# Four-layer modulated transformer with softmax and linear attention, FFNs and mixture-of-experts

A Trainium2 kernel in Tile, and a series of changes to it. Each change is traced through the code, then its result is given.

Two sequences of 1024 tokens by 128 channels stay in SBUF as `x[b]` and pass through four attention and feed-forward layers. Python generators emit the code: `weave` interleaves the `attend` of one unit, `stream` (the `prep` of later units, paced by `steps` and `LEAD`) and the background generator `bg`. TensorE writes score, projection and accumulator tiles in the PSUM pools, ScalarE and VectorE evacuate them, GpSimd adds up the layer-2 exponentials for the softmax denominators and SP issues the DMAs. Tiles rotate through tagged slots, such as 22 for `h2`, 20 for `f4` and 3 for `psA`, granted in the order in which the code first writes them. Dependencies are derived from overlapping tile accesses, with `chain` adding order among some matmuls.

## The inputs

The reference program's inputs, by name, type and shape:

~~~text
L0_attn_query: float32 [2, 1024, 128]
L0_attn_Wq: float32 [128, 128]
L0_attn_Wk: float32 [128, 128]
L0_attn_Wv: float32 [128, 128]
L0_attn_Wo: float32 [128, 128]
L0_attn_lambda_q1: float32 [4]
L0_attn_lambda_k1: float32 [4]
L0_attn_lambda_q2: float32 [4]
L0_attn_lambda_k2: float32 [4]
L0_attn_subln_w: float32 [8]
L0_ffn_W1: float32 [512, 128]
L0_ffn_b1: float32 [512]
L0_ffn_W2: float32 [128, 512]
L0_ffn_b2: float32 [128]
L0_ffn_scale: float32 []
L0_c: float32 [2, 128]
L0_wmod: float32 [128, 768]
L1_attn_wq_w: float32 [128, 128]
L1_attn_wq_b: float32 [128]
L1_attn_wk_w: float32 [128, 128]
L1_attn_wk_b: float32 [128]
L1_attn_wv_w: float32 [128, 128]
L1_attn_wv_b: float32 [128]
L1_attn_wo_w: float32 [128, 128]
L1_attn_wo_b: float32 [128]
L1_ffn_W_r: float32 [128, 128]
L1_ffn_W_k: float32 [128, 128]
L1_ffn_W_v: float32 [128, 128]
L1_ffn_mu_r: float32 [128]
L1_ffn_mu_k: float32 [128]
L1_c: float32 [2, 128]
L1_wmod: float32 [128, 768]
L2_attn_w_kv_down: float32 [128, 128]
L2_attn_w_kv_up: float32 [128, 2048]
L2_attn_w_q: float32 [128, 1024]
L2_attn_w_out: float32 [1024, 128]
L2_ffn_router_w: float32 [64, 128]
L2_ffn_e_bias: float32 [64]
L2_ffn_gate_w: float32 [64, 128, 64]
L2_ffn_up_w: float32 [64, 128, 64]
L2_ffn_down_w: float32 [64, 64, 128]
L2_ffn_sh_gate_w: float32 [128, 256]
L2_ffn_sh_up_w: float32 [128, 256]
L2_ffn_sh_down_w: float32 [256, 128]
L2_c: float32 [2, 128]
L2_wmod: float32 [128, 768]
L3_attn_Wq: float32 [128, 128]
L3_attn_Wk: float32 [128, 128]
L3_attn_Wv: float32 [128, 128]
L3_attn_Wo: float32 [128, 128]
L3_attn_norm_const: float32 [1, 16, 1, 1]
L3_ffn_W1: float32 [512, 128]
L3_ffn_b1: float32 [512]
L3_ffn_W2: float32 [128, 512]
L3_ffn_b2: float32 [128]
L3_ffn_scale: float32 []
L3_c: float32 [2, 128]
L3_wmod: float32 [128, 768]
~~~

## The kernel

This version passes the check below. Parts that the changes do not touch are left out, as marked.

~~~python
import math
from contextlib import ExitStack
import numpy as np
import concourse.bass as bass
import concourse.tile as tile
from concourse import bass_utils, mybir
from concourse.masks import make_identity
F32 = mybir.dt.float32
BF = mybir.dt.bfloat16
F16 = mybir.dt.float16
I32 = mybir.dt.int32
AF = mybir.ActivationFunctionType
ALU = mybir.AluOpType
AX = mybir.AxisListType
NOSYNC = mybir.DependencyInfo(mybir.DependencyClass.NoSync, mybir.DependencyReason.DATA)
NB = 2
T = 1024
C = 128
NT = T // 128
LAMBDA_INIT = float(0.8 - 0.6 * np.exp(-0.3 * 12))
NEG = -1.0e30
NP2 = 34
LEAD = (0.3, 0.3, 0.15)
class Net:
    def __init__(self, ctx, tc, ins, out, stop=99):
        self.tc, self.nc, self.I, self.out, self.stop = tc, tc.nc, ins, out, stop
        P = lambda name, bufs, **k: ctx.enter_context(tc.tile_pool(name=name, bufs=bufs, **k))
        self.cp = P("const", 1)
        self.wk = P("work", 1)
        self.psA = P("psA", 3, space=bass.MemoryType.PSUM)
        self.psV = P("psV", 2, space=bass.MemoryType.PSUM)
        self.psS = P("psS", 3, space=bass.MemoryType.PSUM)
        self.dr = P("dr", 2, space=bass.MemoryType.DRAM)
        self.n = 0
    def uid(self, s):
        self.n += 1
        return f"{s}_{self.n}"
    def const(self, shape, dt=F32, tag="c"):
        name = self.uid(tag)
        return self.cp.tile(shape, dt, tag=name, name=name)
    def work(self, shape, dt, tag, bufs=2):
        return self.wk.tile(shape, dt, tag=tag, name=self.uid(tag), bufs=bufs)
    def f4(self, shape=None, dt=F32):
        return self.work(shape or [128, T], dt, "f4", 20)
    def f2(self, shape=None, dt=F32):
        return self.work(shape or [128, 512], dt, "f2", 6)
    def rsm(self, shape, dt=F32):
        return self.work(shape, dt, "rs", 5)
    def rtile(self, shape):
        return self.work(shape, F32, "rt", 4)
    def h2(self, dt=BF):
        return self.work([128, T], dt, "h2", 22)
    def A(self, dt=F32, n=512):
        return self.psA.tile([128, n], dt, tag="A", name=self.uid("A"))
    def S(self, dt=F32, n=512):
        return self.psS.tile([128, n], dt, tag="S", name=self.uid("S"))
    def V(self):
        return self.psV.tile([128, 512], F32, tag="V", name=self.uid("V"))
    def load(self, name, shape=None, dt=F32):
        ap = self.I[name]
        t = self.const(list(shape or ap.shape), dt, tag=name)
        self.nc.sync.dma_start(t, ap)
        return t
    def load_bc(self, name, parts=128):
        ap = self.I[name]
        n = ap.shape[-1]
        t = self.const([parts, n], F32, tag=name)
        self.nc.sync.dma_start(t, ap.to_broadcast([parts, n]))
        return t
    def mm(self, *a, **k):
        return self.nc.tensor.matmul(*a, **k)
    def chain(self, instrs):
        for p, q in zip(instrs, instrs[1:]):
            self.tc.add_manual_dep(q.ins, p.ins.name, NOSYNC, reason="order")
    def weave(self, *gens):
        live = [[g, n, 0, lim] for g, n, lim in gens]
        while live:
            e = min(live, key=lambda e: (e[2] + 0.5) / e[1])
            if e[3] is not None and e[2] >= e[3]:
                live.remove(e)
                continue
            try:
                next(e[0])
                e[2] += 1
            except StopIteration:
                live.remove(e)
    @staticmethod
    def run(gen):
        for _ in gen:
            pass
    def rsqrt(self, out, v, shape, tag, eps=None, mul=None, floor=None):
        nc = self.nc
        def mk(dt, k):
            return self.rsm(shape, dt) if shape[1] > 64 else self.work(shape, dt, tag + k, 2)
        w = mk(F32, "w")
        if floor is not None:
            nc.vector.tensor_scalar(w, v, floor, None, ALU.max)
        else:
            nc.vector.tensor_scalar(w, v, 1.0 if mul is None else mul, eps, ALU.mult, ALU.add)
        u = mk(F32, "u")
        nc.vector.tensor_scalar(u, w, -0.5, None, ALU.mult)
# ... lines 102 to 162 left out
    def ln(self, b, l, which):
        nc, x = self.nc, self.x[b]
        ms = self.modS[l]
        shift, scale = ms[:, 2 * which, b:b + 1], ms[:, 2 * which + 1, b:b + 1]
        st = self.work([128, NT, 6], F32, "lnst")
        mv = self.work([128, NT, 2], F32, "lnmv")
        for t in range(NT):
            nc.vector.bn_stats(st[:, t, :], x[:, t, :])
            nc.vector.bn_aggr(mv[:, t, :], st[:, t, :])
        yield
        rs = self.work([128, NT], F32, "lnrs")
        self.rsqrt(rs, mv[:, :, 1], [128, NT], "lnq", eps=1e-5)
        hT = self.f4()
        for h in range(2):
            a = self.S()
            for i in range(4):
                t = 4 * h + i
                xn = self.work([128, C], F32, "xn", 3)
                nc.vector.tensor_scalar(xn, x[:, t, :], mv[:, t, 0:1], rs[:, t:t + 1], ALU.subtract, ALU.mult)
                nc.tensor.transpose(a[:, i * 128:i * 128 + 128], xn, self.ident)
            if h == 0:
                nc.scalar.activation(hT[:, 0:512], a, AF.Identity, bias=shift, scale=scale)
            else:
                nc.vector.tensor_scalar(hT[:, 512:1024], a, scale, shift, ALU.mult, ALU.add)
            yield
        return hT
    def add_bias(self, b, l, which, bias_bc):
        nc = self.nc
        bg = self.work([128, 128], F32, "bg")
        nc.gpsimd.tensor_tensor(bg, bias_bc, self.G[l][:, b, which, :], ALU.mult)
        nc.gpsimd.tensor_tensor(self.x[b], self.x[b], bg.unsqueeze(1).to_broadcast([128, NT, 128]), ALU.add)
    def gated(self, w, l, b, which, tag="wg", nrep=1):
        o = self.work([128, nrep, 128], F32, tag)
        g = self.G[l][:, b, which, :]
        self.nc.vector.tensor_tensor(o, w, g.unsqueeze(1).to_broadcast([128, nrep, 128]), ALU.mult)
        return o
    def out_proj(self, b, actT, w):
        nc = self.nc
        n = len(actT)
        xf = self.x[b].rearrange("p t c -> p (t c)")
        for h in range(2):
            a = self.S()
            for i in range(4):
                t = 4 * h + i
                for k in range(n):
                    self.mm(a[:, i * 128:i * 128 + 128], actT[k][:, t * 128:t * 128 + 128], w[:, k, :], start=(k == 0), stop=(k == n - 1))
            s = slice(512 * h, 512 * h + 512)
            nc.vector.tensor_tensor(xf[:, s], xf[:, s], a, ALU.add)
            yield
    def proj_parts3(self, w, hT, bias, scale, nm):
# ... lines 213 to 228 left out
        d = self.dr.tile([3, 128, T], BF, tag="d" + nm, name=self.uid("d" + nm))
# ... lines 230 to 232 left out
    def small_attn(self, b, hT, at, wq, wk, wv, nh, qscale, qb, kb, vb, escale, keymask):
# ... lines 234 to 254 left out
        R = nx + 2 * nh
        Km, Ke = 96 + nx, 96 + R
        mcol = 4 if keymask else 0
        def stack(g, res):
# ... lines 259 to 276 left out
            M = self.work([128, NT * nh, 2], F32, "M", 2)
# ... lines 278 to 286 left out
            MB = self.work([128, NT, R], BF, "MB", 2)
# ... lines 288 to 298 left out
        def attend(G, res):
            heads = heads_of(G, res)
            ev = None
            last = None
            def av(acc, s, P):
                seq = []
                for j in range(4):
                    hv = heads[j][2]
                    seq.append(self.mm(acc[32 * j:32 * j + 32, :], vP[:, s, 9 * hv:9 * hv + 32], P[j // 2][:, j % 2, :], start=(s == 0), stop=(s == NT - 1)))
                self.chain(seq)
            def norm(acc, h):
                ev = self.f2()
                nc.scalar.copy(ev, acc)
                a = self.S()
                for i in range(4):
                    nc.tensor.transpose(a[:, i * 128:i * 128 + 128], ev[:, i * 128:i * 128 + 128], self.ident)
                th = slice(4 * h, 4 * h + 4)
                o = a.rearrange("p (t j d) -> p (t j) d", t=4, j=4)
                rz = self.work([128, 16], F32, "rz", 2)
                nc.vector.reciprocal(rz, o[:, :, 8])
                rzb = rz.unsqueeze(2).to_broadcast([128, 16, 8])
                if nh == 4:
                    rzp = rz.rearrange("p (r two) -> p r two", two=2)
                    nc.vector.tensor_scalar(rzp[:, :, 1], rzp[:, :, 1], self.nlam, None, ALU.mult)
                    n = self.work([128, 16, 8], F32, "on", 2)
                    nc.vector.tensor_tensor(n, o[:, :, 0:8], rzb, ALU.mult)
                    nv = n.rearrange("p (t r two) d -> p t r two d", t=4, two=2)
                    nc.vector.tensor_tensor(at[:, th, 16 * G:16 * G + 16].rearrange("p t (r d) -> p t r d", r=2), nv[:, :, :, 0, :], nv[:, :, :, 1, :], ALU.add)
                else:
                    nc.vector.tensor_tensor(at[:, th, 32 * G:32 * G + 32].rearrange("p t (j d) -> p t j d", j=4), o[:, :, 0:8].rearrange("p (t j) d -> p t j d", j=4), rz.rearrange("p (t j) -> p t j", j=4).unsqueeze(3).to_broadcast([128, 4, 4, 8]), ALU.mult)
            for h in range(2):
                acc = self.V()
                for s in range(NT):
                    P = [self.f4([128, 2, 512]) for _ in range(2)]
# ... lines 333 to 346 left out
        def stacks(G, res):
            for g in range(npg * G, npg * G + npg):
                yield from stack(g, res)
        def heads_of(G, res):
            hs = []
            for i, (qs, kz) in enumerate(res):
                for j in range(nh):
                    h = (npg * G + i) * nh + j
                    hs.append((qs, kz[j], h // 2 if nh == 4 else h))
            return hs
        return stacks, attend
    def attn_out(self, b, at, w):
        nc = self.nc
        aT = self.f4()
        for h in range(2):
            a = self.S()
            for i in range(4):
                nc.tensor.transpose(a[:, i * 128:i * 128 + 128], at[:, 4 * h + i, :], self.ident)
            nc.scalar.copy(aT[:, 512 * h:512 * h + 512], a)
            yield
        yield from self.out_proj(b, [aT], w)
# ... lines 368 to 384 left out
    def a0_pre(self, b, U):
        hT = yield from self.ln(b, 0, 0)
        at = U["at"] = self.f4([128, NT, 128])
        U["fn"] = yield from self.small_attn(b, hT, at, self.w0[:, 0, :], self.w0[:, 1, :], self.w0[:, 2, :], 4, 0.5, None, None, None, 1.0, False)
# ... lines 389 to 402 left out
    def f_setup(self, l):
        p = f"f{l}"
        d = dict(b1=self.load(p + "b1"), b2=self.load_bc(p + "b2"), sc=self.load_bc(p + "sc", 8))
        if l == 0:
            self.mk8 = self.load("mk8")
        setattr(self, p, d)
    def ffn(self, b, l):
        nc = self.nc
        d = getattr(self, f"f{l}")
        hT = yield from self.ln(b, l, 1)
        self.add_bias(b, l, 1, d["b2"])
        a = self.S()
        nc.tensor.transpose(a[0:8, 0:128], hT[:, 1:16:2], self.ident)
        nc.tensor.transpose(a[0:8, 128:256], hT[:, 2:17:2], self.ident)
        ev = self.work([8, 128], F32, "ev", 2)
        od = self.work([8, 128], F32, "od", 2)
        nc.vector.tensor_copy(ev, a[0:8, 0:128])
        nc.vector.tensor_scalar(od, a[0:8, 128:256], d["sc"], None, ALU.mult)
        r1 = self.f2([8, 4, 128])
        nc.vector.tensor_tensor(r1, ev.unsqueeze(1).to_broadcast([8, 4, 128]), self.mk8[:, 0:4].unsqueeze(2).to_broadcast([8, 4, 128]), ALU.mult)
        r2 = self.f2([8, 4, 4, 32])
        evc = ev.rearrange("p (i c) -> p c i", c=4)
        for c in range(4):
            nc.vector.tensor_tensor(r2[:, c], evc[:, c].unsqueeze(1).to_broadcast([8, 4, 32]), self.mk8[:, 4:8].unsqueeze(2).to_broadcast([8, 4, 32]), ALU.mult)
        m1, m2 = self.S(), self.S()
        self.mm(m1, od, r1.rearrange("p r i -> p (r i)"), start=True, stop=True)
        self.mm(m2, od, r2.rearrange("p c r i -> p (c r i)"), start=True, stop=True)
        yield
        w1, w2 = self.rtile([128, 512]), self.rtile([128, 512])
        nc.sync.dma_start(w1, self.I[f"f{l}W1"])
        nc.sync.dma_start(w2, self.I[f"f{l}W2"])
        nc.vector.tensor_tensor(w1, w1, m1, ALU.add)
        nc.vector.tensor_tensor(w2, w2, m2, ALU.add)
        w2g = w2.rearrange("p (c o) -> p c o", c=4)
        nc.vector.tensor_tensor(w2g, w2g, self.G[l][:, b, 1, :].unsqueeze(1).to_broadcast([128, 4, 128]), ALU.mult)
        gT = [self.f4() for _ in range(4)]
        gl = []
        for c in range(4):
            for h in range(2):
                a = self.A()
                self.mm(a, w1[:, c * 128:c * 128 + 128], hT[:, 512 * h:512 * h + 512], start=True, stop=True)
                gl.append(nc.scalar.activation(gT[c][:, 512 * h:512 * h + 512], a, AF.Gelu, bias=d["b1"][:, c:c + 1]))
        self.chain(gl)
        yield
        yield from self.out_proj(b, gT, w2g)
    def a1_setup(self):
        self.w1 = self.load("w1")
        self.b1 = self.load("b1")
        self.bv1 = self.load_bc("bv1")
        self.bo1 = self.load_bc("bo1")
    def a1_pre(self, b, U):
        hT = yield from self.ln(b, 1, 0)
        self.add_bias(b, 1, 0, self.bo1)
        at = U["at"] = self.f4([128, NT, 128])
        U["fn"] = yield from self.small_attn(b, hT, at, self.w1[:, 0, :], self.w1[:, 1, :], self.w1[:, 2, :], 2, 1.0, self.b1[:, 0:1], self.b1[:, 1:2], self.bv1, 8.0 ** -0.5, True)
    def a1_post(self, b, U):
        wo = self.gated(self.w1[:, 3:4, :], 1, b, 0)
        yield from self.attn_out(b, U["at"], wo)
    def f1_setup(self):
        self.wf1 = self.load("wf1")
        self.mu1 = self.load("mu1")
        self.mu1c = self.const([128, 2], F32, tag="mu1c")
        self.nc.vector.tensor_scalar(self.mu1c, self.mu1, -1.0, 1.0, ALU.mult, ALU.add)
    def f1(self, b):
# ... lines 467 to 471 left out
        for i in range(2):
            xm = self.f4()
            tp = self.f4()
            nc.vector.tensor_scalar(tp[:, 1:T], hT[:, 0:T - 1], self.mu1c[:, i:i + 1], None, ALU.mult)
            nc.vector.memset(tp[:, 0:1], 0.0)
            nc.vector.scalar_tensor_tensor(xm, hT, self.mu1[:, i:i + 1], tp, ALU.mult, ALU.add)
            xs.append(xm)
        kT = self.f4()
        for h in range(2):
            c = slice(512 * h, 512 * h + 512)
            a = self.A()
            self.mm(a, self.wf1[:, 1, :], xs[1][:, c], start=True, stop=True)
            rk = self.f2()
            nc.scalar.activation(rk, a, AF.Relu)
            nc.vector.tensor_tensor(kT[:, c], rk, rk, ALU.mult)
        yield
        xf = self.x[b].rearrange("p t c -> p (t c)")
        for h in range(2):
            c = slice(512 * h, 512 * h + 512)
            a = self.A()
            for i in range(4):
                t = 4 * h + i
                self.mm(a[:, i * 128:i * 128 + 128], xs[0][:, t * 128:t * 128 + 128], self.wf1[:, 0, :], start=True, stop=True)
            th = self.f2()
            nc.scalar.activation(th, a, AF.Tanh, scale=0.5)
            a = self.S()
            for i in range(4):
                t = 4 * h + i
                self.mm(a[:, i * 128:i * 128 + 128], kT[:, t * 128:t * 128 + 128], wv[:, 0, :], start=True, stop=True)
            nc.vector.scalar_tensor_tensor(th, th, 1.0, a, ALU.add, ALU.mult)
            nc.vector.tensor_tensor(xf[:, c], xf[:, c], th, ALU.add)
            yield
    def a2_setup(self):
        nc = self.nc
        self.wkd = self.load("wkd")
        o = self.h2(F16)
        nc.gpsimd.memset(o[0:2, :], 1.0)
        self.onesh = self.dr.tile([2, T], F16, tag="onesh", name="onesh", bufs=1)
        nc.sync.dma_start(self.onesh, o[0:2, :])
        cm = self.load("cmask")
        self.cmb = self.const([128, 2, 128], BF, tag="cmb")
        nc.vector.tensor_copy(self.cmb, cm)
    def a2_pre(self, b, U):
        nc = self.nc
        hT = yield from self.ln(b, 2, 0)
        if b == 0:
            self.w2 = [self.f4() for _ in range(4)]
            for i, nm in enumerate(("wku", "wku", "wq2", "wo2")):
                nc.sync.dma_start(self.w2[i], self.I[nm][:, 1024 * i:1024 * i + 1024] if i < 2 else self.I[nm])
        wk, wv, wq = self.w2[:3]
        wo = self.f4([128, 8, 128])
        nc.vector.tensor_tensor(wo, self.w2[3].rearrange("p (k c) -> p k c", k=8), self.G[2][:, b, 0, :].unsqueeze(1).to_broadcast([128, 8, 128]), ALU.mult)
        yield
        lat = self.f4()
        for h in range(2):
            c = slice(512 * h, 512 * h + 512)
            a = self.A()
            self.mm(a, self.wkd, hT[:, c], start=True, stop=True)
            nc.scalar.copy(lat[:, c], a)
        yTs = []
        pend = U["pend"] = []
        def flush():
            while pend:
                pend.pop(0)()
        U["flush"] = flush
        def prep(p, res):
            q1 = [self.h2(F16) for _ in range(2)]
            k1 = [self.h2(F16) for _ in range(2)]
            k2 = [self.h2(F16) for _ in range(2)]
            for h in range(2):
                c = slice(512 * h, 512 * h + 512)
                a = self.A()
                self.mm(a, wq[:, p * 128:p * 128 + 128], hT[:, c], start=True, stop=True)
                for u in range(2):
                    r, ro = slice(64 * u, 64 * u + 64), slice(64 - 64 * u, 128 - 64 * u)
                    nc.scalar.activation(q1[u][r, c], a[r], AF.Copy, scale=0.125)
                    nc.vector.scalar_tensor_tensor(q1[u][ro, c], a[r], 0.125, q1[u][r, c], ALU.mult, ALU.subtract)
                a = self.A()
                self.mm(a, wk[:, p * 128:p * 128 + 128], lat[:, c], start=True, stop=True)
                for u in range(2):
                    r = slice(64 * u, 64 * u + 64)
                    nc.scalar.copy(k1[u][r, c], a[r])
                    nc.vector.tensor_tensor(k2[u][r, c], a[r], k1[u][r, c], ALU.subtract)
                yield
            for u in range(2):
                r, ro = slice(64 * u, 64 * u + 64), slice(64 - 64 * u, 128 - 64 * u)
                nc.sync.dma_start(k1[u][ro], k1[u][r])
                nc.sync.dma_start(k2[u][ro.start + 2:ro.stop], k2[u][r.start + 2:r.stop])
                nc.sync.dma_start(k2[u][ro.start:ro.start + 2], self.onesh)
            yield
            v = self.f4([128, NT, 128])
            vf = v.rearrange("p t c -> p (t c)")
            for h in range(2):
                a = self.A()
                for i in range(4):
                    t = 4 * h + i
                    self.mm(a[:, i * 128:i * 128 + 128], lat[:, t * 128:t * 128 + 128], wv[:, p * 128:p * 128 + 128], start=True, stop=True)
                nc.scalar.copy(vf[:, 512 * h:512 * h + 512], a)
            yield
            M = self.work([128, NT * 2, 2], F32, "M2", 2)
            nc.vector.memset(M[:, 0:8, 1:2], 3.0e38)
            for t in range(NT):
                L = 128 * (t + 1)
                for u in range(2):
                    for o in range(0, L, 512):
                        n = min(512, L - o)
                        d = o + n == L
                        sc = self.S()
                        self.mm(sc[:, 0:n], q1[u][:, t * 128:t * 128 + 128], k1[u][:, o:o + n], start=True, stop=not d)
                        if d:
                            self.mm(sc[:, n - 128:n], self.identb, self.cmb[:, 0, :], start=False, stop=True)
                        nc.vector.tensor_reduce(M[:, 2 * t + u, o // 512:o // 512 + 1], sc[:, 0:n], axis=AX.X, op=ALU.max, negate=True)
                        yield
            q2 = [self.h2(F16) for _ in range(2)]
            for u in range(2):
                nc.sync.dma_start(q2[u], q1[u])
            M1 = self.work([128, NT * 2], F32, "M21", 2)
            nc.vector.tensor_tensor(M1, M[:, :, 0], M[:, :, 1], ALU.min)
            M1 = M1.rearrange("p (t u) -> p t u", u=2)
            MB = self.work([128, NT, 2, 2], F16, "MB2", 2)
            nc.vector.tensor_copy(MB[:, :, :, 0], M1)
            nc.vector.tensor_tensor(MB[:, :, :, 1], M1, MB[:, :, :, 0], ALU.subtract)
            for u in range(2):
                o = 64 - 64 * u
                at = self.S(F16, T)
                for t in range(NT):
                    nc.tensor.transpose(at[o:o + 2, t * 128:t * 128 + 128], MB[:, t, u, :], self.identh)
                nc.scalar.copy(q2[u][o:o + 2, :], at[o:o + 2, :])
            res += [q1, k1, q2, k2, v]
        def attend(p, cur):
            q1, k1, q2, k2, v = cur
            if p % 2 == 0:
                yTs.append([self.f4(), self.f4()])
            yT = yTs[-1]
            last = None
            def av(acc, c, s, P):
                lo = max(128 * s - 512 * c, 0)
                self.chain([self.mm(acc[64 * u:64 * u + 64, lo:], v[:, s, 64 * u:64 * u + 64], P[:, u, lo:], start=(s == 0), stop=(s == 4 * c + 3)) for u in range(2)])
            def norm(acc, c, Z):
                zp = self.S()
                for u in range(2):
                    self.mm(zp[64 * u:64 * u + 64, :], self.ones, Z[:, u, :], start=True, stop=True)
                rz = self.f2()
                nc.vector.reciprocal(rz, zp)
                nc.vector.tensor_tensor(yT[p % 2][:, 512 * c:512 * c + 512], acc, rz, ALU.mult)
            Zs = {}
            for c in range(2):
                acc = self.V()
                Z = Zs[c] = self.f4([128, 2, 512])
                for s in range(4 * c + 4):
                    lo = max(128 * s - 512 * c, 0)
                    n = 512 - lo
                    q0 = 512 * c + lo
                    P = self.f4([128, 2, 512])
                    for u in range(2):
                        sc = self.A()
                        self.mm(sc[:, 0:n], k1[u][:, s * 128:s * 128 + 128], q1[u][:, q0:q0 + n], start=True, stop=False)
                        self.mm(sc[:, 0:n], k2[u][:, s * 128:s * 128 + 128], q2[u][:, q0:q0 + n], start=False, stop=(s < 4 * c))
                        if s >= 4 * c:
                            self.mm(sc[:, 0:128], self.identb, self.cmb[:, 1, :], start=False, stop=True)
                        nc.scalar.activation(P[:, u, lo:], sc[:, 0:n], AF.Exp)
                        yield
                    if s == 0:
                        P0 = P
                    elif s == 1:
                        if lo:
                            nc.scalar.copy(Z[:, :, 0:lo], P0[:, :, 0:lo])
                        nc.gpsimd.tensor_tensor(Z[:, :, lo:], P0[:, :, lo:], P[:, :, lo:], ALU.add)
                    else:
                        nc.gpsimd.tensor_tensor(Z[:, :, lo:], Z[:, :, lo:], P[:, :, lo:], ALU.add)
                    if last is not None:
                        av(*last)
                        if last[1] != c:
                            pend.append(lambda a=last[0]: norm(a, 0, Zs[0]))
                    if s == 2:
                        flush()
                    last = (acc, c, s, P)
            av(*last)
            pend.append(lambda: norm(acc, 1, Zs[1]))
            if p % 2 == 1:
                pend.append(lambda: self.run(self.out_proj(b, yT, wo[:, p - 1:p + 1, :])))
        U["fn"] = (prep, attend)
    def a2_post(self, b, U):
        U["flush"]()
        yield
    def f2_setup(self):
        nc = self.nc
        self.rt = self.load("rt")
        self.eb = self.load_bc("eb")
        self.sel = self.const([128, 64], F16, tag="sel")
        nc.vector.tensor_copy(self.sel[0:64, :], self.ident[0:64, 0:64])
        nc.vector.tensor_copy(self.sel[64:128, :], self.ident[64:128, 64:128])
        self.tri = self.load_bc("tri")
    def route(self, b, hT):
        nc = self.nc
        a = self.A()
        for t in range(NT):
            self.mm(a[:, t * 64:t * 64 + 64], hT[:, t * 128:t * 128 + 128], self.rt, start=True, stop=True)
        sc = self.rtile([128, NT, 64])
        scf = sc.rearrange("p t e -> p (t e)")
        nc.scalar.activation(scf, a[:, 0:512], AF.Sigmoid)
        sb = self.rtile([128, NT, 64])
        nc.vector.tensor_tensor(sb, sc, self.eb.unsqueeze(1).to_broadcast([128, NT, 64]), ALU.add)
        NG = NT * 8
        hi = sb.rearrange("p t (g e) -> p (t g) e", e=8)
        lo = None
        n = 4
        while n:
            h2 = self.rsm([128, NG, 4])
            l2 = self.rsm([128, NG, 4])
            nc.vector.tensor_tensor(h2[:, :, 0:n], hi[:, :, 0:n], hi[:, :, n:2 * n], ALU.max)
            nc.vector.tensor_tensor(l2[:, :, 0:n], hi[:, :, 0:n], hi[:, :, n:2 * n], ALU.min)
            if lo is not None:
                ml = self.rsm([128, NG, 4])
                nc.vector.tensor_tensor(ml[:, :, 0:n], lo[:, :, 0:n], lo[:, :, n:2 * n], ALU.max)
                nc.vector.tensor_tensor(l2[:, :, 0:n], l2[:, :, 0:n], ml[:, :, 0:n], ALU.max)
            hi, lo = h2, l2
            n //= 2
        gs = self.work([128, NT, 8], F32, "rgs", 1)
        nc.vector.tensor_tensor(gs.rearrange("p t g -> p (t g)"), hi[:, :, 0], lo[:, :, 0], ALU.add)
        yield
        big = self.rtile([128, NT, 64])
        eqm = self.rtile([128, NT, 64])
        for t in range(NT):
            mine = gs[:, t, :].unsqueeze(2).to_broadcast([128, 8, 8])
            other = gs[:, t, :].unsqueeze(1).to_broadcast([128, 8, 8])
            nc.vector.tensor_tensor(big[:, t, :].rearrange("p (a c) -> p a c", a=8), other, mine, ALU.is_gt)
            nc.vector.tensor_tensor(eqm[:, t, :].rearrange("p (a c) -> p a c", a=8), other, mine, ALU.is_equal)
        nc.vector.tensor_tensor(eqm, eqm, self.tri.unsqueeze(1).to_broadcast([128, NT, 64]), ALU.mult)
        nc.vector.tensor_tensor(big, big, eqm, ALU.add)
        rank = self.work([128, NG], F32, "rrank", 1)
# ... lines 703 to 705 left out
        mk = self.rtile([128, NT, 64])
        nc.vector.tensor_tensor(mk.rearrange("p t (g e) -> p (t g) e", e=8), sb.rearrange("p t (g e) -> p (t g) e", e=8), pen.unsqueeze(2).to_broadcast([128, NG, 8]), ALU.add)
        t8 = self.work([128, NT, 8], F32, "rt8", 1)
        rep = self.rtile([128, NT, 64])
# ... lines 710 to 712 left out
        nc.vector.scalar_tensor_tensor(rep, rep, -3.0e38, sc, ALU.is_equal, ALU.mult)
        ws = self.work([128, NT], F32, "rws", 1)
        nc.vector.tensor_reduce(ws, rep, axis=AX.X, op=ALU.add)
        nc.vector.tensor_scalar(ws, ws, 1e-20, None, ALU.add)
        nc.vector.reciprocal(ws, ws)
        nc.vector.tensor_tensor(rep, rep, ws.unsqueeze(2).to_broadcast([128, NT, 64]), ALU.mult)
        wT = self.h2(F16)
        for h in range(2):
            c = slice(512 * h, 512 * h + 512)
            a = self.S()
            for i in range(4):
                nc.tensor.transpose(a[0:64, i * 128:i * 128 + 128], rep[:, 4 * h + i, :], self.ident)
            nc.scalar.copy(wT[0:64, c], a[0:64, :])
            nc.vector.tensor_tensor(wT[64:128, c], a[0:64, :], wT[0:64, c], ALU.subtract)
        yield
        return wT
    def moe_pre(self, b, U):
        hT = yield from self.ln(b, 2, 1)
        wT = yield from self.route(b, hT)
        U["moe"] = (hT, wT)
    def moe(self, b, U):
        nc = self.nc
        hT, wT = U["moe"]
        gB = self.G[2][:, b, 1, :]
        acc = [self.V(), self.V()]
        for p in range(NP2):
            w = self.work([128, 3, 128], F32, "moew", 4)
            nc.sync.dma_start(w, self.I["moe"][:, p])
            for h in range(2):
                cs = slice(512 * h, 512 * h + 512)
                ag, au = self.A(), self.A()
                self.mm(ag, w[:, 0, :], hT[:, cs], start=True, stop=True)
                self.mm(au, w[:, 1, :], hT[:, cs], start=True, stop=True)
                sg = self.f2()
                nc.scalar.activation(sg, ag, AF.Silu)
                hid = self.f2()
                if p < 32:
                    wb = self.S()
                    for e in range(2):
                        self.mm(wb[64 * e:64 * e + 64, :], self.sel[:, 2 * p + e:2 * p + e + 1].to_broadcast([128, 64]), wT[:, cs], start=True, stop=True)
                    nc.vector.tensor_tensor(sg, sg, au, ALU.mult)
                    nc.vector.tensor_tensor(hid, sg, wb, ALU.mult)
                else:
                    nc.vector.tensor_tensor(hid, sg, au, ALU.mult)
                seq = []
                for t in range(4):
                    seq.append(self.mm(acc[h][:, t * 128:t * 128 + 128], hid[:, t * 128:t * 128 + 128], w[:, 2, :], start=(p == 0 and t == 0), stop=(p == NP2 - 1 and t == 3)))
                if p == 0:
                    self.chain(seq)
                yield
        for h in range(2):
            y = self.f2([128, 4, 128])
            xb = self.x[b][:, 4 * h:4 * h + 4, :]
            nc.vector.tensor_tensor(y, acc[h].rearrange("p (t c) -> p t c", t=4), gB.unsqueeze(1).to_broadcast([128, 4, 128]), ALU.mult)
            nc.vector.tensor_tensor(xb, xb, y, ALU.add)
    def a3_setup(self):
        nc = self.nc
        self.w3 = self.load("w3")
        self.bd = self.load("bd")
        ncv = self.load("nconst")
        s = self.const([128, 1], F32, tag="ncs")
        nc.scalar.activation(s, ncv, AF.Tanh, scale=0.5)
        ln = math.log(1024.0)
        nc.vector.tensor_scalar(s, s, -0.5 * ln, -0.5 * ln, ALU.mult, ALU.add)
        self.vs = self.const([128, 1], F32, tag="ncv")
        nc.scalar.activation(self.vs, s, AF.Exp)
    def a3(self, b):
        nc = self.nc
        hT = yield from self.ln(b, 3, 0)
        wo = self.gated(self.w3[:, 3:4, :], 3, b, 0)
        wqkv = self.w3[:, 0:3, :].rearrange("p a c -> p (a c)")
        qkv = [self.f4([128, 2, 384]) for _ in range(4)]
        NH = NT * 32
        ss = self.rsm([128, NH])
        for i2 in range(2):
            for t in range(4):
                a = self.A()
                c = (4 * i2 + t) * 128
                self.mm(a[:, 0:384], hT[:, c:c + 128], wqkv, start=True, stop=True)
                nc.scalar.copy(qkv[2 * i2 + t // 2][:, t % 2, :], a[:, 0:384])
            sq = self.f4([128, 4, 256])
            for i in range(2):
                nc.scalar.activation(sq[:, 2 * i:2 * i + 2], qkv[2 * i2 + i][:, :, 0:256], AF.Square)
            nc.vector.tensor_reduce(ss[:, 128 * i2:128 * i2 + 128], sq.rearrange("p t (h d) -> p (t h) d", d=8), axis=AX.X, op=ALU.add)
        yield
        rn = self.rsm([128, NH])
        self.rsqrt(rn, ss, [128, NH], "rn3q", floor=1e-24)
        for t in range(NT):
            v = qkv[t // 2][:, t % 2, 0:256].rearrange("p (h d) -> p h d", d=8)
            nc.vector.tensor_tensor(v, v, rn[:, 32 * t:32 * t + 32].unsqueeze(2).to_broadcast([128, 32, 8]), ALU.mult)
        qT = self.f4()
        for h in range(2):
            a = self.S()
            for i in range(4):
                nc.tensor.transpose(a[:, i * 128:i * 128 + 128], qkv[2 * h + i // 2][:, i % 2, 0:128], self.ident)
            nc.scalar.copy(qT[:, 512 * h:512 * h + 512], a)
        yield
        a = self.A()
        for t in range(NT):
            self.mm(a[:, 0:128], qkv[t // 2][:, t % 2, 256:384], qkv[t // 2][:, t % 2, 128:256], start=(t == 0), stop=(t == NT - 1))
        kv = self.work([128, 128], F32, "kv3", 2)
        nc.vector.scalar_tensor_tensor(kv, a[:, 0:128], self.vs, self.bd, ALU.mult, ALU.mult)
        a = self.S()
        self.mm(a[:, 0:128], kv, wo[:, 0, :], start=True, stop=True)
        m = self.work([128, 1, 128], F32, "m3", 2)
        nc.vector.tensor_copy(m[:, 0, :], a[:, 0:128])
        yield from self.out_proj(b, [qT], m)
    def finish(self, b):
        self.nc.sync.dma_start(self.out[b].rearrange("(t p) c -> p t c", p=128), self.x[b])
    def build(self):
        self.setup()
        self.a0_setup()
        nb = range(NB)
        U = {(i, b): {} for i in range(3) for b in nb}
        pres = (self.a0_pre, self.a1_pre, self.a2_pre)
        posts = (self.a0_post, self.a1_post, self.a2_post)
        nun = (8, 4, 8)
        def mids(i, b):
            if i == 0:
                yield from self.ffn(b, 0)
            elif i == 1:
                yield from self.f1(b)
            if b == 0:
                self.mod(i + 1)
            yield
            if i < 2:
                yield from pres[i + 1](b, U[i + 1, b])
            else:
                yield from self.moe_pre(b, U[2, b])
        def setups(i):
            if i == 0:
                self.f_setup(0)
                yield
                self.a1_setup()
                self.f1_setup()
                yield
                self.a2_setup()
                yield
                self.f2_setup()
                self.a3_setup()
                self.f_setup(3)
        units = [(i, b, g) for i in range(3) for b in nb for g in range(nun[i])]
        steps = (66, 67, 29)
        res = {}
        pos = [0]
        def stream():
            for k, (i, b, g) in enumerate(units):
                r = []
                for _ in U[i, b]["fn"][0](g, r):
                    pos[0] += 1
                    yield
                res[k] = r
                pos[0] += 1
                yield
        cum = np.cumsum([steps[u[0]] for u in units])
        st = stream()
        self.run(self.a0_pre(0, U[0, 0]))
        while 0 not in res:
            next(st)
        bg = None
        for k, (i, b, g) in enumerate(units):
            n = nun[i]
            if g == 0:
                if (i, b) == (0, 0):
                    def start():
                        yield from self.a0_pre(1, U[0, 1])
                        yield from setups(0)
                    bg = start()
                else:
                    pi, pb = (i, 0) if b == 1 else (i - 1, 1)
                    def between(pi=pi, pb=pb):
                        yield from posts[pi](pb, U[pi, pb])
                        yield from mids(pi, pb)
                    bg = between()
            while k not in res:
                next(st)
            gens = [(U[i, b]["fn"][1](g, res.pop(k)), 66 if i < 2 else 26, None)]
            if g < n - 2:
                per = -(-18 // (n - 2))
                gens.append((bg, per, per if g < n - 3 else None))
            if k + 1 < len(units):
                goal = cum[k + 1]
                if k + 2 < len(units):
                    goal += int(LEAD[units[k + 2][0]] * steps[units[k + 2][0]])
                m = int(goal - pos[0])
                if m > 0:
                    gens.append((st, m if k + 2 < len(units) and LEAD[units[k + 2][0]] else 0.8 * m, m))
            self.weave(*gens)
            if g == n - 3:
                self.run(bg)
        def last(b):
            yield from self.a3(b)
            yield from self.ffn(b, 3)
            self.finish(b)
        def pre1():
            yield from self.a2_post(1, U[2, 1])
            yield from self.moe_pre(1, U[2, 1])
        self.weave((self.moe(0, U[2, 0]), 68, None), (pre1(), 10, None))
        self.weave((self.moe(1, U[2, 1]), 68, None), (last(0), 20, None))
        self.run(last(1))
_OUTS = [((NB, T, C), "float32")]
def _layout(I):
    f = lambda k: np.asarray(I[k])
    t = lambda k: f(k).T
    d = {}
    d["x"] = f("L0_attn_query")
    d["cT"] = np.concatenate([f(f"L{l}_c") for l in range(4)], 0).T
    d["wmod"] = np.stack([f(f"L{l}_wmod") for l in range(4)])
    d["w0"] = np.stack([t("L0_attn_" + n) for n in ("Wq", "Wk", "Wv", "Wo")], 1)
    d["lam"] = np.concatenate([f("L0_attn_lambda_" + n) for n in ("q1", "k1", "q2", "k2")])[None]
    d["subln"] = np.tile(f("L0_attn_subln_w"), 16)[:, None]
    for l in (0, 3):
# ... lines 925 to 943 left out
    for n in ("gate", "up"):
        r = f(f"L2_ffn_{n}_w").transpose(1, 0, 2).reshape(128, 32, 128)
        m.append(np.concatenate([r, f(f"L2_ffn_sh_{n}_w").reshape(128, 2, 128)], 1))
    r = f("L2_ffn_down_w").reshape(32, 128, 128).transpose(1, 0, 2)
    m.append(np.concatenate([r, f("L2_ffn_sh_down_w").reshape(2, 128, 128).transpose(1, 0, 2)], 1))
    d["moe"] = np.stack(m, 2)
    d["w3"] = np.stack([t("L3_attn_" + n) for n in ("Wq", "Wk", "Wv", "Wo")], 1)
    d["nconst"] = np.repeat(f("L3_attn_norm_const").reshape(16), 8)[:, None]
# ... lines 952 to 970 left out
    d["bd"] = (i[:, None] // 8 == i[None, :] // 8).astype(np.float32)
    return {k: np.ascontiguousarray(v) for k, v in d.items()}
def build(nc, arrays, stop=99):
    ins = {k: nc.dram_tensor(f"in_{k}_dram", v.shape, mybir.dt.from_np(v.dtype), kind="ExternalInput").ap() for k, v in arrays.items()}
    outs = [nc.dram_tensor(f"out_{i}_dram", s, mybir.dt.from_np(np.dtype(d)), kind="ExternalOutput").ap() for i, (s, d) in enumerate(_OUTS)]
    with tile.TileContext(nc) as tc, ExitStack() as ctx:
        Net(ctx, tc, ins, outs[0], stop).build()
def kernel(**inputs):
    import concourse.bacc as _bacc
    from concourse.bass_utils import run_bass_kernel_spmd as _run
    nc = _bacc.Bacc("TRN2", target_bir_lowering=False, num_devices=1)
    arrays = _layout(inputs)
    build(nc, arrays)
    r = _run(nc, [{f"in_{k}_dram": v for k, v in arrays.items()}], core_ids=[0])
    return r.results[0]["out_0_dram"]
~~~

## The check

Each version is built for the chip and then run in the instruction-level simulator with its race detector on. The run must end, and the outputs must be finite and agree with the reference within bounds. A version can fail by a data race (a PSUM bank conflict among them), a semaphore race, a deadlock, NaN or inf, wrong values, a read of memory that it has not written, or a refusal by the build. The simulator fills memory that was never written with NaN and refuses most reads of bytes that still belong to an earlier tile. Tile gives a tile its slot at its first write; tiles of one tag take their slots in the order in which the code first writes them, while other ready work may be reordered; a deadlock over slots is found when the kernel is built.

## Change 1, to the kernel above

~~~diff
--- before.py
+++ after.py
@@ -537,7 +537,7 @@
         def prep(p, res):
             q1 = [self.h2(F16) for _ in range(2)]
             k1 = [self.h2(F16) for _ in range(2)]
-            k2 = [self.h2(F16) for _ in range(2)]
+            q2, k2 = [self.h2(F16) for _ in range(2)], [self.h2(F16) for _ in range(2)]
             for h in range(2):
                 c = slice(512 * h, 512 * h + 512)
                 a = self.A()
@@ -552,7 +552,6 @@
                     r = slice(64 * u, 64 * u + 64)
                     nc.scalar.copy(k1[u][r, c], a[r])
                     nc.vector.tensor_tensor(k2[u][r, c], a[r], k1[u][r, c], ALU.subtract)
-                yield
             for u in range(2):
                 r, ro = slice(64 * u, 64 * u + 64), slice(64 - 64 * u, 128 - 64 * u)
                 nc.sync.dma_start(k1[u][ro], k1[u][r])
~~~

The change calls `tile()` for `q2` together with `k2` and removes one `yield` from the projection loop of `prep`, leaving `steps` at 29. Two things are to be checked: whether the slot order of `h2` remains sound with the first write of `q2` where it was, and whether `goal`, computed from `steps`, keeps `stream` within a lead that the `h2` slots can hold.

The line `q2 = [self.h2(F16) for _ in range(2)]` further down still rebinds the name, and only that pair is written. The new early pair takes no slot, so the write order of `h2` is unchanged.

`prep` now yields 1 + 1 + 24 times and `stream` adds one: 27 steps against 29 in `steps`. Layer-2 units are 24 to 39. After unit 35, `goal` counts 13 × 29 + 4 = 381 = 14 × 27 + 3 layer-2 steps, so the projections of 38 are already emitted. Units 36 and 37 hold 16 `h2` slots, `wT` one, and 38's `q1`, `k1` and `k2[0]` five: 22. `k2[1]`, needed by the `self.onesh` DMA and by the subtractions, waits for 36.

Those subtractions pin both key tiles `a` of 38 in `psA`. Unit 39's first step, at 24.5/29, follows 22 scores of 36 and precedes the two of `s` = 7. Its query `a` takes the third slot and waits for `q1`, queued behind `k2[1]`. Its key `a` gets none, so 36's last scores never run. The `moew` loads stall behind this.

Verdict: it deadlocks.

Result: the version deadlocked.

~~~text
DeadlockException: Deadlock detected!
Tile moew_6376_21019 (needed by I-21020, InstDMACopy from kernel.py::739) is waiting for a slot of tag 'moew' of pool 'work' (bufs=4); all of that tag's slots are held by moew_6328_20857, moew_6339_20891, moew_6354_20951, moew_6365_20985.
Tile h2_6057_19773 (needed by I-19803, InstDMACopy from kernel.py::559) is waiting for a slot of tag 'h2' of pool 'work' (bufs=22); all of that tag's slots are held by h2_5861_19004, h2_5862_19005, h2_5863_19006, h2_5864_19007, h2_5867_19010, h2_5868_19011, h2_5891_19131, h2_5954_19397, h2_5955_19398, h2_5960_19426, h2_5961_19427, h2_5962_19428, h2_5963_19429, h2_5966_19432, h2_5967_19433, h2_6043_19732, h2_6044_19733, h2_6050_19766, h2_6051_19767, h2_6052_19768, h2_6053_19769, h2_6056_19772.
[cut]
~~~

## Change 2, to the kernel above

~~~diff
--- before.py
+++ after.py
@@ -904,10 +904,7 @@
             yield from self.a3(b)
             yield from self.ffn(b, 3)
             self.finish(b)
-        def pre1():
-            yield from self.a2_post(1, U[2, 1])
-            yield from self.moe_pre(1, U[2, 1])
-        self.weave((self.moe(0, U[2, 0]), 68, None), (pre1(), 10, None))
+        self.weave((self.moe(0, U[2, 0]), 68, None), (self.moe_pre(1, U[2, 1]), 10, None))
         self.weave((self.moe(1, U[2, 1]), 68, None), (last(0), 20, None))
         self.run(last(1))
 _OUTS = [((NB, T, C), "float32")]
~~~

The change drops `pre1`, so that `moe_pre(1, ...)` is woven with `moe(0, ...)` directly, without `a2_post` for batch 1. Two things are to be checked: whether the `psV` slots used by the last `attend` are free for the two `acc` tiles of `moe`, and whether every closure in `pend` of `U[2, 1]` has been run before `moe_pre` reads `self.x[1]`.

`attend` of the last unit, `p` = 7, runs its first half into one `acc` and queues that `norm` at `s` = 0 of `c` = 1; the `flush()` at `s` = 2 reads it. The second `acc` is last touched by `av(*last)` with `s` = 7, because its `norm` is only queued and never emitted here. Each slot of `psV` is released after the last recorded access, so both come free for `acc = [self.V(), self.V()]` in `moe`.

After that unit `pend` of `U[2, 1]` holds two closures: `norm(acc, 1, Zs[1])` and the `out_proj` with `wo[:, p - 1:p + 1, :]`, blocks 6 and 7 of 8. Only `flush` pops them. It is called in `attend`, which has ended, and in `a2_post`. `between` calls `a2_post` for batch 0 only, and the removed `pre1` held the call for batch 1.

The two closures are therefore never run. `x[1]` lacks a quarter of the layer-2 output projection for every token when `ln` in `moe_pre(1, ...)` reads it, and the rest of batch 1 is computed from wrong values.

Verdict: it gives wrong values.

Result: the version gave wrong values.

~~~text
output 0 (2, 1024, 128): relative error 2.715e-01 (under 2e-2 is asked for); farthest at (1, 452, 98): 51.53117752075195 for -5.709607124328613
~~~

## Change 3, to the kernel above

~~~diff
--- before.py
+++ after.py
@@ -8,6 +8,7 @@
 F32 = mybir.dt.float32
 BF = mybir.dt.bfloat16
 F16 = mybir.dt.float16
+FR = mybir.dt.float32r
 I32 = mybir.dt.int32
 AF = mybir.ActivationFunctionType
 ALU = mybir.AluOpType
@@ -546,6 +547,7 @@
                     r, ro = slice(64 * u, 64 * u + 64), slice(64 - 64 * u, 128 - 64 * u)
                     nc.scalar.activation(q1[u][r, c], a[r], AF.Copy, scale=0.125)
                     nc.vector.scalar_tensor_tensor(q1[u][ro, c], a[r], 0.125, q1[u][r, c], ALU.mult, ALU.subtract)
+                yield
                 a = self.A()
                 self.mm(a, wk[:, p * 128:p * 128 + 128], lat[:, c], start=True, stop=True)
                 for u in range(2):
@@ -567,7 +569,7 @@
                     t = 4 * h + i
                     self.mm(a[:, i * 128:i * 128 + 128], lat[:, t * 128:t * 128 + 128], wv[:, p * 128:p * 128 + 128], start=True, stop=True)
                 nc.scalar.copy(vf[:, 512 * h:512 * h + 512], a)
-            yield
+                yield
             M = self.work([128, NT * 2, 2], F32, "M2", 2)
             nc.vector.memset(M[:, 0:8, 1:2], 3.0e38)
             for t in range(NT):
@@ -730,40 +732,70 @@
         hT = yield from self.ln(b, 2, 1)
         wT = yield from self.route(b, hT)
         U["moe"] = (hT, wT)
+    def split(self, hi, lo, v, eng=None):
+        self.nc.scalar.copy(hi, v)
+        (eng or self.nc.vector).tensor_tensor(lo, v, hi.bitcast(F32), ALU.subtract)
     def moe(self, b, U):
         nc = self.nc
         hT, wT = U["moe"]
         gB = self.G[2][:, b, 1, :]
+        hh, hl = self.f4(dt=FR), self.f4(dt=FR)
+        for h in range(2):
+            cs = slice(512 * h, 512 * h + 512)
+            self.split(hh[:, cs], hl[:, cs], hT[:, cs])
         acc = [self.V(), self.V()]
-        for p in range(NP2):
+        three = ((0, 0), (0, 1), (1, 0))
+        def down(p, h, hid, ws):
+            for k, (i, j) in enumerate(three):
+                self.mm(acc[h], ws[:, i, 2, :], hid[:, j], start=(p == 0 and k == 0), stop=(p == NP2 - 1 and k == 2))
+        q = []
+        def retire(n):
+            while len(q) > n:
+                p, h, sg, ws, hid = q[0]
+                down(p, h, hid, ws)
+                q.pop(0)
+        def weights(p):
             w = self.work([128, 3, 128], F32, "moew", 4)
             nc.sync.dma_start(w, self.I["moe"][:, p])
+            ws = self.f4([128, 2, 3, 128], FR)
+            self.split(ws[:, 0], ws[:, 1], w)
+            return ws
+        W = [weights(0)]
+        for p in range(NP2):
+            ws = W.pop(0)
             for h in range(2):
                 cs = slice(512 * h, 512 * h + 512)
                 ag, au = self.A(), self.A()
-                self.mm(ag, w[:, 0, :], hT[:, cs], start=True, stop=True)
-                self.mm(au, w[:, 1, :], hT[:, cs], start=True, stop=True)
+                for o, n in ((ag, 0), (au, 1)):
+                    for k, (i, j) in enumerate(three):
+                        self.mm(o, ws[:, i, n, :], (hh, hl)[j][:, cs], start=(k == 0), stop=(k == 2))
                 sg = self.f2()
                 nc.scalar.activation(sg, ag, AF.Silu)
-                hid = self.f2()
                 if p < 32:
                     wb = self.S()
                     for e in range(2):
                         self.mm(wb[64 * e:64 * e + 64, :], self.sel[:, 2 * p + e:2 * p + e + 1].to_broadcast([128, 64]), wT[:, cs], start=True, stop=True)
-                    nc.vector.tensor_tensor(sg, sg, au, ALU.mult)
-                    nc.vector.tensor_tensor(hid, sg, wb, ALU.mult)
-                else:
-                    nc.vector.tensor_tensor(hid, sg, au, ALU.mult)
-                seq = []
-                for t in range(4):
-                    seq.append(self.mm(acc[h][:, t * 128:t * 128 + 128], hid[:, t * 128:t * 128 + 128], w[:, 2, :], start=(p == 0 and t == 0), stop=(p == NP2 - 1 and t == 3)))
-                if p == 0:
-                    self.chain(seq)
+                retire(1)
+                nc.vector.tensor_tensor(sg, sg, au, ALU.mult)
+                if p < 32:
+                    nc.vector.tensor_tensor(sg, sg, wb, ALU.mult)
+                if q:
+                    self.split(q[-1][4][:, 0], q[-1][4][:, 1], q[-1][2], nc.gpsimd)
+                q.append((p, h, sg, ws, self.f4([128, 2, 512], FR)))
+                if h == 0 and p + 1 < NP2:
+                    W.append(weights(p + 1))
                 yield
-        for h in range(2):
+        self.split(q[-1][4][:, 0], q[-1][4][:, 1], q[-1][2], nc.gpsimd)
+        retire(0)
+        for h in range(2):
+            ev = self.f2()
+            nc.scalar.copy(ev, acc[h])
+            a = self.S()
+            for i in range(4):
+                nc.tensor.transpose(a[:, i * 128:i * 128 + 128], ev[:, i * 128:i * 128 + 128], self.ident)
             y = self.f2([128, 4, 128])
             xb = self.x[b][:, 4 * h:4 * h + 4, :]
-            nc.vector.tensor_tensor(y, acc[h].rearrange("p (t c) -> p t c", t=4), gB.unsqueeze(1).to_broadcast([128, 4, 128]), ALU.mult)
+            nc.vector.tensor_tensor(y, a.rearrange("p (t c) -> p t c", t=4), gB.unsqueeze(1).to_broadcast([128, 4, 128]), ALU.mult)
             nc.vector.tensor_tensor(xb, xb, y, ALU.add)
     def a3_setup(self):
         nc = self.nc
@@ -852,7 +884,7 @@
                 self.a3_setup()
                 self.f_setup(3)
         units = [(i, b, g) for i in range(3) for b in nb for g in range(nun[i])]
-        steps = (66, 67, 29)
+        steps = (66, 67, 32)
         res = {}
         pos = [0]
         def stream():
~~~

The change computes `moe` with split `float32r` operands, delays each down projection, transposes its result at the end, and adds yields to `prep` with `steps` at 32. Two things are to be checked: whether each `hid` is written by `split` before `retire` passes it to `down`, and whether the 20 `f4` slots cover `hh`, `hl`, `ws` and `hid` beside the tiles of the woven generator.

`moe` takes 68 steps, 0 to 67. In step n, `retire(1)` passes entry n − 2 to `down`, then `split` writes the `hid` of `q[-1]`, entry n − 1, and entry n is appended. Each entry is split one step before its `down`. After the loop `q` holds 66 and 67: step 67 split 66, the line after the loop splits 67, and `retire(0)` follows.

In code order `moe` keeps `hh`, `hl`, one written `hid` and up to three `ws` (p − 1 until its `h` = 1 entry retires, p, and p + 1): 6 slots of `f4`. Within `moe`, `hT` is read only by the opening splits. `pre1` adds `wo`, two `yT`, one `Z` and the next `hT`; `last(0)` adds at most five, as with `hT` and four `qkv` or four `gT`. The total of 11 stays below 20, so each tile can be granted in turn.

`prep` yields 4 + 1 + 2 + 24 = 31 times and `stream` adds one, equal to the 32 in `steps`, so the lead does not drift.

Verdict: it passes the check.

Result: the version passed the check.

## Change 4, to the kernel above

~~~diff
--- before.py
+++ after.py
@@ -642,18 +642,15 @@
                     if last is not None:
                         av(*last)
                         if last[1] != c:
-                            pend.append(lambda a=last[0]: norm(a, 0, Zs[0]))
-                    if s == 2:
-                        flush()
+                            norm(last[0], 0, Zs[0])
                     last = (acc, c, s, P)
             av(*last)
-            pend.append(lambda: norm(acc, 1, Zs[1]))
+            norm(acc, 1, Zs[1])
             if p % 2 == 1:
-                pend.append(lambda: self.run(self.out_proj(b, yT, wo[:, p - 1:p + 1, :])))
+                yield from self.out_proj(b, yT, wo[:, p - 1:p + 1, :])
         U["fn"] = (prep, attend)
     def a2_post(self, b, U):
-        U["flush"]()
-        yield
+        return iter(())
     def f2_setup(self):
         nc = self.nc
         self.rt = self.load("rt")
~~~

The change runs `norm` and `out_proj` inside `attend` at the points where they were queued on `pend`, and makes `a2_post` an empty iterator. Two things are to be checked: whether `acc` and `Zs` are complete at each direct `norm` call, and whether the `psS`, `psV` and `f4` slots can still be granted in order with `zp`, `rz` and `yT` first written earlier.

The `av` call lags one trip. At `c` = 1, `s` = 0, `av(*last)` issues the `s` = 3 matmuls with `stop=(s == 4 * c + 3)` true, and `Zs[0]` received its last GpSimd add on the trip before. `norm(last[0], 0, Zs[0])` names the old `acc`, not the new one. After the loop `av(*last)` issues `s` = 7, and `Zs[1]` has its seventh add, before `norm(acc, 1, Zs[1])`. The recorded overlaps order these reads behind the writes. For odd `p` both `yT` tiles are complete when `out_proj` reads them.

`norm` has no yield: `zp` and `rz` are written and read out within it, one slot of 3 and one of 6. The `acc` of `c` = 1 is first written at `s` = 1, after the first `norm`, so one of 2 `psV` slots is live. `Z` of `c` = 0 ends before `Z` of `c` = 1 begins; the queue kept two until `s` = 2, so `f4` demand does not rise although `yT` is written two trips sooner. `prep` keeps its 28 yields plus one, matching 29. `x[b]` is complete when `attend` ends, so the empty `a2_post` loses nothing.

Verdict: it passes the check.

Result: the version passed the check.

## Change 5, on top of change 3

~~~diff
--- before.py
+++ after.py
@@ -21,7 +21,7 @@
 LAMBDA_INIT = float(0.8 - 0.6 * np.exp(-0.3 * 12))
 NEG = -1.0e30
 NP2 = 34
-LEAD = (0.3, 0.3, 0.15)
+LEAD = (0.3, 0.3, 0.25)
 class Net:
     def __init__(self, ctx, tc, ins, out, stop=99):
         self.tc, self.nc, self.I, self.out, self.stop = tc, tc.nc, ins, out, stop
@@ -547,7 +547,6 @@
                     r, ro = slice(64 * u, 64 * u + 64), slice(64 - 64 * u, 128 - 64 * u)
                     nc.scalar.activation(q1[u][r, c], a[r], AF.Copy, scale=0.125)
                     nc.vector.scalar_tensor_tensor(q1[u][ro, c], a[r], 0.125, q1[u][r, c], ALU.mult, ALU.subtract)
-                yield
                 a = self.A()
                 self.mm(a, wk[:, p * 128:p * 128 + 128], lat[:, c], start=True, stop=True)
                 for u in range(2):
~~~

The change raises the third entry of `LEAD` to 0.25 and removes the `yield` between the two projections in `prep`, with `steps` left at 32. Two things are to be checked: whether the `goal` built from `steps` and `LEAD` keeps `stream` to a lead for which the `h2` slots suffice, and whether `U[i, b]["fn"]` is set before `stream` reaches that batch's first unit.

`prep` now yields 2 + 1 + 2 + 24 times and `stream` adds one: 30 steps against 32, while the lead becomes `int(0.25 * 32)`, 8. Layer-2 units are 24 to 39. After unit 35, `goal` counts 13 × 32 + 8 = 424 = 14 × 30 + 4 layer-2 steps, so 38's projections are emitted. Units 36 and 37 hold 16 `h2` slots, batch 0's `wT` one, and 38's `q1`, `k1` and `k2[0]` five: all 22. `k2[1]`, written by the `self.onesh` DMA and the subtractions, waits for 36.

Both key tiles `a` of 38 stay in `psA` for those subtractions. Unit 39's first step, at 26.5/32 = 0.828, follows 22 scores of 36, ahead of the two of `s` = 7. Its query `a` fills the third slot and waits for `q1`, behind `k2[1]`; its key `a` is next in line. The scores that would free 36 stand behind it, as do the consumers of `moew`.

`U[2, 1]["fn"]` is set no later than unit 29, which runs `bg` to its end and where `goal` is 232 of the 240 steps before unit 32. That place holds.

Verdict: it deadlocks.

Result: the version deadlocked.

~~~text
DeadlockException: Deadlock detected!
Tile moew_6345_21016 (needed by I-21017, InstDMACopy from kernel.py::758) is waiting for a slot of tag 'moew' of pool 'work' (bufs=4); all of that tag's slots are held by moew_6298_20831, moew_6305_20852, moew_6317_20896, moew_6333_20969.
Tile h2_6026_19738 (needed by I-19778, InstDMACopy from kernel.py::561) is waiting for a slot of tag 'h2' of pool 'work' (bufs=22); all of that tag's slots are held by h2_5831_18970, h2_5832_18971, h2_5833_18972, h2_5834_18973, h2_5835_18974, h2_5836_18975, h2_5862_19095, h2_5928_19366, h2_5929_19367, h2_5934_19400, h2_5935_19401, h2_5936_19402, h2_5937_19403, h2_5938_19404, h2_5939_19405, h2_6013_19695, h2_6014_19696, h2_6021_19733, h2_6022_19734, h2_6023_19735, h2_6024_19736, h2_6025_19737.
[cut]
~~~
